# A change to a kernel

A Trainium2 kernel in raw Bass. Each change is traced through the code before it is run; then its result is given, and at the end why.

## The inputs

From the reference program:

~~~python
kernel_name = 'mk_flamingo_gated_d2_seqx_r8_74a391'
~~~

The reference program's inputs, by name, type and shape:

~~~text
x: float32 [8, 128, 128]
ctx_1024: float32 [8, 120, 128]
g_xattn: float32 [2]
g_ffn: float32 [2]
L0_xattn_ln_gamma: float32 [128]
L0_xattn_ln_beta: float32 [128]
L0_xattn_w_q: float32 [128, 1024]
L0_xattn_w_kv: float32 [128, 2048]
L0_xattn_w_out: float32 [1024, 128]
L0_xattn_b_out: float32 [128]
L0_xattn_gate: float32 [1]
L0_ffn_gate_w: float32 [128, 8]
L0_ffn_gate_b: float32 [8]
L0_ffn_w1: float32 [8, 128, 256]
L0_ffn_b1: float32 [8, 256]
L0_ffn_w2: float32 [8, 256, 128]
L0_ffn_b2: float32 [8, 128]
L1_xattn_Wq: float32 [128, 128]
L1_xattn_bq: float32 [128]
L1_xattn_Wk: float32 [128, 128]
L1_xattn_bk: float32 [128]
L1_xattn_Wv: float32 [128, 128]
L1_xattn_bv: float32 [128]
L1_ffn_Wr1: float32 [128, 32]
L1_ffn_br1: float32 [32]
L1_ffn_Wr2: float32 [32, 8]
L1_ffn_br2: float32 [8]
L1_ffn_Ws1: float32 [128, 512]
L1_ffn_bs1: float32 [512]
L1_ffn_Ws2: float32 [512, 128]
L1_ffn_bs2: float32 [128]
L1_ffn_We1: float32 [8, 128, 512]
L1_ffn_be1: float32 [8, 512]
L1_ffn_We2: float32 [8, 512, 128]
L1_ffn_be2: float32 [8, 128]
~~~

## The kernel

This version passes the check below. Parts that the changes do not touch are left out, as marked.

~~~python
import concourse.bass as bass
from concourse import mybir
from contextlib import ExitStack
F32 = mybir.dt.float32
F32R = mybir.dt.float32r
BF16 = mybir.dt.bfloat16
I32 = mybir.dt.int32
U32 = mybir.dt.uint32
ALU = mybir.AluOpType
ACT = mybir.ActivationFunctionType
AX = mybir.AxisListType.X
BANKS = 8
EPS = 1e-5
def flamingo_kernel(nc: bass.Bass, t, out: bass.AP):
    B, TOK, C = t["x"].shape
    SK = t["ctx_1024"].shape[1]
    INNER = t["L0_xattn_w_q"].shape[1]
    DH = 64
    H = INNER // DH
    CH = INNER // 128
    N = B * TOK
    HALF = N // 2
    HB = B // 2
    KHALF = HB * SK
    SCALE0 = float(DH) ** -0.5
    SCALE1 = float(C) ** -0.5
    E = t["L0_ffn_w1"].shape[0]
    HID0 = t["L0_ffn_w1"].shape[2]
    HC0 = HID0 // 128
    HID1 = t["L1_ffn_We1"].shape[2]
    HC1 = HID1 // 128
    R1 = t["L1_ffn_Wr1"].shape[1]
    HG = 4
    GROUPS = H // HG
    STEPS = B * GROUPS
    TILES = 2 * HALF // 128 + E - 1
    TG = 4
    TGROUPS = -(-TILES // TG)
    SLOTS = TILES * 128
    PAGES = HALF // 128
    RING = 3
    CW = C + 2
    FREE = 1 + 2 * HALF
    def group_tiles(g):
        return range(TG * g, min(TG * (g + 1), TILES))
    LT, LPV, LY = 3, 4, 7
    X0, X0N = "x", "x normed"
    schedule = []
    def expert_units(p):
        return [(1, p, e) for e in range(E)]
    def route_items(n, p):
        return [("logits", n, p), ("top", n, p), ("hot", n, p), ("weights", n, p), ("wT", n, p), ("b2", n, p)]
    def tile_items(lag=2):
        for j in range(TILES + lag):
            if j < TILES:
                if j % TG == TG - 2 and j // TG + 1 < TGROUPS:
                    schedule.append(("gT", j // TG + 1))
                schedule.append(("upt", j))
            if j >= lag:
                schedule.append(("dnt", j - lag))
    def norm_items(n, p):
        return [("stats", n, p), ("xhat", n, p), ("xT", n, p)]
    AHEAD = 7
# ... lines 64 to 66 left out
    unit_at = {unit: u for u, unit in enumerate(units)}
    chunks_of = {1: HC0, 3: HC1}
    def add_units(mine, between):
        rest = list(between)
        def some():
            if rest:
                schedule.extend(rest.pop(0))
        for n, p, e in mine:
            u = unit_at[(n, p, e)]
            schedule.extend(("up", n, p, e, c) for c in range(chunks_of[n]))
            some()
            if u:
                schedule.append(("down", *units[u - 1]))
            some()
        return rest
    def parts_of(unit):
        return [("part", *unit, i) for i in range(HB)]
    def add_second_units(mine, between, last, into_last):
        rest = list(between)
        summed = []
        def some():
            if rest:
                schedule.extend(rest.pop(0))
        for unit in mine:
            schedule.extend(("up", *unit, c) for c in range(0, HC1 // 2))
            if last is not None and last[0] == 1:
                schedule.append(("down", *last))
                last = None
            schedule.extend(summed)
            some()
            schedule.extend(("up", *unit, c) for c in range(HC1 // 2, HC1))
            some()
            if last is not None:
                schedule.extend(parts_of(last)[0:HB // 2])
                some()
                schedule.extend(parts_of(last)[HB // 2:])
                some()
                summed = [("down", *last)]
            last = unit
        schedule.extend(parts_of(last)[0:HB // 2])
        schedule.extend(summed)
        schedule.extend(into_last)
        schedule.extend(parts_of(last)[HB // 2:])
        schedule.append(("down", *last))
        return rest
    def one_by_one(items):
        return [[item] for item in items]
    schedule += [("ctxT", 0), ("split", "w_v", 0), ("split", "w_v", 1), ("ctxT", 1)]
    schedule += [("v0", 0, 0), ("v0", 0, 1), ("stats", X0, 0), ("v0", 1, 0), ("v0", 1, 1)]
    schedule += [("split", "w_k", 0), ("xhat", X0, 0), ("stats", X0, 1), ("v0", 2, 0), ("v0", 2, 1)]
    schedule += [("stats", X0N, 0), ("split", "w_k", 1), ("xhat", X0, 1), ("v0", 3, 0), ("v0", 3, 1)]
    schedule += [("cols",), ("xhat", X0N, 0), ("stats", X0N, 1), ("v0", 4, 0), ("v0", 4, 1)]
    schedule += [("split", "w_q", 0), ("xhat", X0N, 1), ("split", "w_q", 1)]
    schedule += [("v0", b, p) for b in range(5, B) for p in range(2)]
    for c in range(CH):
        schedule += [("k0", c, p) for p in range(2)]
        schedule += {3: [("xT", 0, 0)], 4: [("xT", 0, 1)], 7: [("xbias", 0)]}.get(c, [])
    schedule += [("q0", c, 0) for c in range(CH)]
    for c in range(CH):
        schedule += [("attend", c), ("q0", c, 1)]
        if c >= 4 and c % 2 == 0:
            schedule.append(("split", "w1", (c - 4) // 2))
    first_done = HB * GROUPS - 1 + LY + 1
    early = first_done - 5
    ahead = {early: ("stats", 1, (0, HB // 2)), early + 1: ("xhat", 1, (0, HB // 2))}
    spaced = dict(zip((0, 1, 4, 7, 8, 9, 10, 12), [("stats", 1, (HB // 2, HB)), ("xhat", 1, (HB // 2, HB)),
                                                   ("xT", 1, 0), *route_items(1, 0)[:-1]]))
    tail = expert_units(0)[:3]
    for i in range(CH, STEPS + LY):
        schedule.append(("attend", i))
        if 4 <= i < 4 + 2 * E and i % 2 == 0:
            schedule.append(("split", "w1", (i - 4) // 2))
        if i in ahead:
            schedule.append(ahead[i])
        if i - first_done in spaced:
            schedule.append(spaced[i - first_done])
        if i in (STEPS, STEPS + 2, STEPS + 4):
            add_units([tail.pop(0)], [])
    n_tail = 3 - len(tail)
    def with_gaps(items, after):
        return [part for item in items for part in ([[item], []] if item[0] in after else [[item]])]
    attend1 = {p: with_gaps(norm_items(2, p) + [("q1", p), ("s1", p), ("s1exp", p), ("pT1", p), ("o1", p)], ("xhat",))
               for p in range(2)}
    into_ff1 = [[("stats", 3, 0)], [("xhat", 3, 0)], [], [], [("xT", 3, 0)], [("r1", 0)],
                [("xbias", 3, 0), ("logits", 3, 0), ("lexp", 3, 0)]]
    splits = [("split", "we1", i) for i in range(E + 1)]
    rest = add_units(expert_units(0)[n_tail:], [[("stats", 1, 1), ("b2", 1, 0)]] + one_by_one(
        [("xhat", 1, 1), ("k1", 0), ("xT", 1, 1), ("logits", 1, 1), ("top", 1, 1), ("v1", 0),
         ("hot", 1, 1), ("weights", 1, 1), ("k1", 1), ("v1", 1), ("wT", 1, 1), ("b2", 1, 1)]))
    chain = [[]] + attend1[0] + into_ff1
    chain = [(rest[k] if k < len(rest) else []) + items for k, items in enumerate(chain)]
    chain = [splits[k:k + 1] + items for k, items in enumerate(chain)]
    chain[0] = [("consts",)] + chain[0]
    rest = add_units(expert_units(1), chain)
    scatters = [("scatter", i) for i in range(HB)]
    rest = [[("stats", 2, 1)], sum(rest, []), [("xhat", 2, 1)], [("xT", 2, 1)], [("q1", 1)],
            [("s1", 1), ("s1exp", 1)], [("top", 3, 0), ("tau", 0)], [("hot", 3, 0), ("weights", 3, 0)], [("pT1", 1)],
            [("wT", 3, 0), ("o1", 1), ("stats", 3, 1)],
            [], [("xhat", 3, 1), ("b2", 3, 0)], [("xT", 3, 1)], [("r1", 1)],
            [("logits", 3, 1), ("lexp", 3, 1), ("xbias", 3, 1)], [("top", 3, 1), ("hot", 3, 1)], [],
            [("rank",), *scatters],
            [("tiles",)], [("pages",)], [("tau", 1)], [("weights", 3, 1)],
            [("wT", 3, 1), ("bias",)], [("b2", 3, 1)]]
    rest = add_second_units(ahead_of_tiles, rest, units[unit_at[ahead_of_tiles[0]] - 1], [("gT", 0)])
    for items in rest:
        schedule.extend(items)
    tile_items()
    add_second_units(behind_tiles, [], None, [])
    schedule.insert(-1, ("comb",))
    def by_scalar(item):
        return item[0] == "v0" or item[2] == 1 or (item[0] == "q0" and item[1] % 2 == 1)
    def part_key(item):
        _, n, p, e, i = item
        return ("down2" if (n, p, e) == units[-1] and i >= HB // 2 else "down", n, p, e)
    fill_at = {}
    fills_of_bank = [0] * BANKS
    def plan(key, bank):
        fill_at[key] = (bank, fills_of_bank[bank])
        fills_of_bank[bank] += 1
    FILLS = ("ctxT", "cols", "v0", "k0", "xT", "q0", "logits", "wT", "b2", "k1", "v1", "q1", "s1", "pT1", "o1",
             "r1", "up", "rank", "bias", "gT", "upt")
    S0_BANKS = (0, 1, 5, 7)
    turn = downs = 0
    step = -1
    for item in schedule:
        if item[0] in FILLS and 0 <= step < STEPS + LY - 1:
            spare = (4, 6) if item[0] == "q0" else (0, 1) if item[0] == "up" else (6,)
            plan(item, spare[turn % len(spare)])
            turn += 1
        elif item[0] in FILLS:
            plan(item, turn % 6)
            turn += 1
        elif item[0] == "dnt" or (item[0] == "down" and item[1] == 1):
            plan(item, 6 + downs % 2)
            downs += 1
        elif item[0] == "part" and (item[4] == 0 or item[1:] == (*units[-1], HB // 2)):
            plan(part_key(item), 6 + downs % 2)
            downs += 1
        elif item[0] == "attend":
            i = step = item[1]
            if i < STEPS and i % 2 == 0:
                plan(("s0", i), S0_BANKS[i % 4])
                plan(("s0", i + 1), S0_BANKS[i % 4 + 1])
            if 0 <= i - LT < STEPS:
                plan(("pT0", i - LT), 2 + i % 2)
            if 0 <= i - LPV < STEPS and (i - LPV) % 2:
                plan(("o0", i - LPV), 4)
            if 0 <= i - LY < STEPS and (i - LY) % GROUPS == GROUPS - 1:
                plan(("y0", (i - LY) // GROUPS), 6)
    with ExitStack() as ctx:
        def sb(name, shape, dt=F32):
            return ctx.enter_context(nc.sbuf_tensor(f"{name}_sb", shape, dt))
        def sem(name):
            return ctx.enter_context(nc.semaphore(name))
        bank = [ctx.enter_context(nc.psum_tensor(f"bank{i}", [128, 512], F32)) for i in range(BANKS)]
        bank_full = [sem(f"bank_full{i}") for i in range(BANKS)]
        bank_read = [sem(f"bank_read{i}") for i in range(BANKS)]
        def ps(key):
            return bank[fill_at[key][0]]
        def full(key):
            return bank_full[fill_at[key][0]]
        def read(key):
            return bank_read[fill_at[key][0]]
        def wait_full(eng, key):
            b, n = fill_at[key]
            eng.wait_ge(bank_full[b], n + 1)
        def wait_read(eng, key):
            b, n = fill_at[key]
            eng.wait_ge(bank_read[b], n + 1)
        def open_bank(eng, key):
            b, n = fill_at[key]
            if n:
                eng.wait_ge(bank_read[b], n)
            return bank[b]
        x = sb("x", [128, B, C])
        ctx_tok = sb("ctx_tok", [SK, B, C])
        ctxT = sb("ctxT", [C, B * SK])
        xnT_hi, xnT_lo = sb("xnT_hi", [C, N], F32R), sb("xnT_lo", [C, N], F32R)
        xhat_wide = sb("xhat", [128, B, CW])
        xhat = xhat_wide[:, :, 0:C]
        xnT = sb("xnT", [C, N])
        w_q = sb("w_q", [C, INNER])
        w_kv = sb("w_kv", [C, 2 * INNER])
        w_out = sb("w_out", [128, CH, C])
        w1 = sb("w1", [C, E, HID0])
        w2 = sb("w2", [128, E, HC0, C])
        with ExitStack() as turn1:
            def sb1(name, shape, dt=F32):
                return turn1.enter_context(nc.sbuf_tensor(f"{name}_sb", shape, dt))
            w_q_hi, w_q_lo = sb1("w_q_hi", [C, INNER], F32R), sb1("w_q_lo", [C, INNER], F32R)
        we2 = sb("we2", [128, E + 1, HC1, C])
        wqkv1 = sb("wqkv1", [C, 3, C])
        gate_w = sb("gate_w", [C, E])
        wr1 = sb("wr1", [C, R1])
        wr2 = sb("wr2", [R1, E])
        b2_0 = sb("b2_0", [E, C])
        b2_1 = sb("b2_1", [E, C])
        ROW_B1, ROW_BE1, ROW_BS1 = 0, E * HC0, E * HC0 + E * HC1
        ROW_G = ROW_BS1 + HC1
        ROWS = ROW_G + 5
        col_rows_all = sb("col_rows", [128, CW])
        col_rows, zero_rows = col_rows_all[0:ROWS, 0:128], col_rows_all[64:128]
        cols = sb("cols", [128, ROWS])
        GAMMA, BETA, BQ, BK, BR1 = range(ROW_G, ROW_G + 5)
        b_out_row = sb("b_out_row", [128, C])
        bv_row = sb("bv_row", [SK, C])
        bs2_row = sb("bs2_row", [128, C])
        gate_b_row = sb("gate_b_row", [128, E])
        br2_row = sb("br2_row", [128, E])
        gates = sb("gates", [128, 5])
        tanhs = sb("tanhs", [128, 5])
        gA = sb("gA", [128, 1])
        ident = sb("ident", [128, 128])
        iota_e = sb("iota_e", [128, E])
        minus_half = sb("minus_half", [128, B])
        stats = sb("stats", [128, B, 6])
        mv = sb("mv", [128, B, 2])
        veps = sb("veps", [128, B])
        rstd = sb("rstd", [128, B])
        logits = sb("logits", [128, B, E])
        probs = sb("probs", [128, B, E])
        small = sb("small", [128, B])
        small2 = sb("small2", [128, B])
        psum1 = sb("psum1", [128, B])
        top = sb("top", [128, B, 8])
        top_at = sb("top_at", [128, B, 8], U32)
        top_atf = sb("top_atf", [128, B, 8])
        topw = sb("topw", [128, B, 2])
        wts = sb("wts", [128, B, E])
        wtsT = ctx_tok[0:E, :, :].rearrange("p b c -> p (b c)")
        with ExitStack() as turn1:
            ctxT_hi, ctxT_lo = sb1("ctxT_hi", [C, B * SK], F32R), sb1("ctxT_lo", [C, B * SK], F32R)
        with ExitStack() as turn1:
            w1_hi, w1_lo = sb1("w1_hi", [C, E, HID0], F32R), sb1("w1_lo", [C, E, HID0], F32R)
        w1_after = sb("w1_after", [C, 2 * E * HID0])
        hot = sb("hot", [128, 2, B, E])
        hotw = sb("hotw", [128, 2, HB, E])
        pT0_all = sb("pT0", [128, 2, HG, 128])
        pT0_own = pT0_all[0:SK]
        p0_ring = sb("p0", [128, 4, HG, SK])
        negmax = sb("negmax", [128, 2, HG])
        sum0 = sb("sum0", [128, 2, HG])
        recip0 = sb("recip0", [128, 2, HG])
        p0 = [p0_ring[:, (i + 2) % 4] for i in range(4)]
        with ExitStack() as turn1:
            w_v_hi, w_v_lo = sb1("w_v_hi", [C, INNER], F32R), sb1("w_v_lo", [C, INNER], F32R)
            w_k_hi, w_k_lo = sb1("w_k_hi", [C, INNER], F32R), sb1("w_k_lo", [C, INNER], F32R)
        with ExitStack() as turn1:
            qT = sb1("qT", [128, CH, N])
            kT = sb1("kT", [128, CH, B * SK])
            v0 = sb1("v0", [SK, B, H, DH])
        we1 = sb("we1", [C, E + 1, HID1])
        we1_hi, we1_lo = sb("we1_hi", [C, E + 1, HID1], F32R), sb("we1_lo", [C, E + 1, HID1], F32R)
        be1 = sb("be1", [E, HID1])
        before_m = sb("before_m", [128, 128], BF16)
        ones_m = sb("ones_m", [128, 128], BF16)
        lower_e = sb("lower_e", [128, E, E])
        iota_j = sb("iota_j", [128, TILES])
        iota_p = sb("iota_p", [128, 1])
        filled = sb("filled", [128, PAGES])
        sel = sb("sel", [128, HB + 1, E], BF16)
        more = sb("more", [128, E, PAGES])
        tiles_of = sb("tiles_of", [128, E])
        lowers = sb("lowers", [128, E, E])
        start_of = sb("start_of", [128, E])
        slot_of = sb("slot_of", [128, HB, E])
        slot_k = sb("slot_k", [128, 2, HB, E])
        slot_f = sb("slot_f", [128, 2, HB])
        slots = sb("slots", [128, 2, HB], I32)
        targets = sb("targets", [128, TILES], I32)
        target_f = sb("target_f", [128, TILES])
        second = sb("second", [128, TILES])
        pad_f = sb("pad_f", [128, TILES])
        free_row = sb("free_row", [128, TILES])
        skipped = sb("skipped", [128, E])
        page_of = sb("page_of", [128, TILES], I32)
        page_f = sb("page_f", [128, TILES])
        past = sb("past", [128, TILES, E])
        tile_ef = sb("tile_ef", [128, TILES])
        tile_e = sb("tile_e", [128, TILES], I32)
        tile_hot = sb("tile_hot", [E, TILES])
        bias_t = sb("bias_t", [128, HC1, TILES])
        comb_w = sb("comb_w", [128, HB, 2])
        hT = sb("hT", [128, 2, HC1, HALF])
        q1T = sb("q1T", [C, N])
        k1T = sb("k1T", [C, B * SK])
        v1 = sb("v1", [SK, B, C])
        r1T = sb("r1T", [R1, N])
        p1 = p0_ring[:].rearrange("p r h k -> p (r h) k")[:, 0:B, :]
        pT1 = w_out[0:SK]
        oT = w_kv[:, :].rearrange("p (r c q) -> p r c q", r=2, q=128)
        def w1_tile(j):
            per = E * HID0 // HID1
            if j < per:
                return w1[:].rearrange("p e h -> p (e h)")[:, HID1 * j:HID1 * (j + 1)]
            if j < 2 * per:
                return w2[:].rearrange("p e k c -> p (e k c)")[:, HID1 * (j - per):HID1 * (j - per + 1)]
            return w1_after[:, HID1 * (j - 2 * per):HID1 * (j - 2 * per + 1)]
        x_rows_wide = w_kv[:, 0:TILES * CW].rearrange("p (j c) -> p j c", c=CW)
# ... lines 366 to 370 left out
        xs_hbm = nc.dram_tensor("xs_hbm", (E * HALF + 128, CW), F32).ap()
        ys_hbm = nc.dram_tensor("ys_hbm", (FREE + SLOTS, C), F32).ap()
# ... lines 373 to 375 left out
        parts = {
            "w_v": (w_kv[:, INNER:], w_v_hi[:], w_v_lo[:]),
            "w_k": (w_kv[:, 0:INNER], w_k_hi[:], w_k_lo[:]),
            "w_q": (w_q[:], w_q_hi[:], w_q_lo[:]),
            "w1": tuple(w[:].rearrange("p e h -> p (e h)") for w in (w1, w1_hi, w1_lo)),
            "we1": tuple(w[:].rearrange("p e h -> p (e h)") for w in (we1, we1_hi, we1_lo)),
        }
        loaded = {}
        for name in ("ctx_0", "ctx_1", "x", "w_v", "w_k", "w_q", "w_out", "cols", "w1", "w2", "we1", "we2", "wqkv1",
                     "router", "rows", "b_out", "gates", "be1", "xs_clear"):
            loaded[name] = sem(f"loaded_{name}")
# ... lines 387 to 416 left out
        sel_ready = sem("sel_ready")
        tile_e_ready = sem("tile_e_ready")
        tile_e_map = sem("tile_e_map")
        tile_hot_ready = sem("tile_hot_ready")
        slots_ready = sem("slots_ready")
        targets_ready = sem("targets_ready")
        returned = sem("returned")
        def split_cols(name, i):
            width = HID0 if name == "w1" else 512
            return slice(width * i, width * (i + 1))
        def half_of(p):
            if isinstance(p, tuple):
                return slice(*p)
            return slice(HB * p, HB * (p + 1))
        def bcast_rows(src, rows):
            return src.rearrange("(a n) -> a n", a=1).partition_broadcast(rows)
        block = ctx.enter_context(nc.Block())
        LOAD_COUNT = {"cols": 8, "rows": 4, "gates": 3, "router": 5, "wqkv1": 3, "we1": 2, "we2": 2}
        def wait_loaded(eng, name):
            eng.wait_ge(loaded[name], 16 * LOAD_COUNT.get(name, 1))
        row = lambda v: v.rearrange("(a n) -> a n", a=1)
        @block.sync
        def _(sp):
            def load(dst, src, name):
                sp.dma_start(dst, src).then_inc(loaded[name], 16)
            load(ctx_tok[:, 0:HB], t["ctx_1024"][0:HB].rearrange("b s c -> s b c"), "ctx_0")
            load(w_kv[:, INNER:], t["L0_xattn_w_kv"][:, INNER:], "w_v")
            load(ctx_tok[:, HB:B], t["ctx_1024"][HB:B].rearrange("b s c -> s b c"), "ctx_1")
            load(x[:], t["x"].rearrange("b s c -> s b c"), "x")
            load(w_kv[:, 0:INNER], t["L0_xattn_w_kv"][:, 0:INNER], "w_k")
            load(w_q[:], t["L0_xattn_w_q"], "w_q")
            sp.wait_ge(zeroed, 1)
            load(col_rows[ROW_B1:ROW_BE1, :], t["L0_ffn_b1"].rearrange("e (k p) -> (e k) p", p=128), "cols")
            load(col_rows[ROW_BE1:ROW_BS1, :], t["L1_ffn_be1"].rearrange("e (k p) -> (e k) p", p=128), "cols")
            load(col_rows[ROW_BS1:ROW_G, :], t["L1_ffn_bs1"].rearrange("(k p) -> k p", p=128), "cols")
            load(col_rows[GAMMA:GAMMA + 1, :], row(t["L0_xattn_ln_gamma"]), "cols")
            load(col_rows[BETA:BETA + 1, :], row(t["L0_xattn_ln_beta"]), "cols")
            load(col_rows[BQ:BQ + 1, :], row(t["L1_xattn_bq"]), "cols")
            load(col_rows[BK:BK + 1, :], row(t["L1_xattn_bk"]), "cols")
            load(col_rows[BR1:BR1 + 1, 0:R1], row(t["L1_ffn_br1"]), "cols")
            load(gates[:, 0:2], bcast_rows(t["g_xattn"], 128), "gates")
            load(gates[:, 2:4], bcast_rows(t["g_ffn"], 128), "gates")
            load(gates[:, 4:5], bcast_rows(t["L0_xattn_gate"], 128), "gates")
            load(b_out_row[:], bcast_rows(t["L0_xattn_b_out"], 128), "b_out")
            load(w_out[:], t["L0_xattn_w_out"].rearrange("(k p) c -> p k c", p=128), "w_out")
            load(w1[:], t["L0_ffn_w1"].rearrange("e c h -> c e h"), "w1")
            load(w2[:], t["L0_ffn_w2"].rearrange("e (k p) c -> p e k c", p=128), "w2")
            wait_full(sp, ("q0", CH - 1, 1))
            load(we2[:, 0:E], t["L1_ffn_We2"].rearrange("e (k p) c -> p e k c", p=128), "we2")
            load(we2[:, E], t["L1_ffn_Ws2"].rearrange("(k p) c -> p k c", p=128), "we2")
            load(xs_hbm.rearrange("(j s) c -> s j c", s=64),
                 zero_rows.unsqueeze(1).broadcast_to([64, E * HALF // 64 + 2, CW]), "xs_clear")
            wait_full(sp, ("s0", STEPS - 1))
            wait_full(sp, ("o0", STEPS - 1))
            load(we1[:, 0, :], t["L1_ffn_Ws1"], "we1")
            load(we1[:, 1:], t["L1_ffn_We1"].rearrange("e c h -> c e h"), "we1")
            load(be1[:], t["L1_ffn_be1"], "be1")
            e_regs = [ctx.enter_context(sp.register(f"w1_of_tile{j}")) for j in range(TILES)]
            page_regs = [ctx.enter_context(sp.register(f"page_of_tile{j}")) for j in range(TILES)]
            sp.wait_ge(tile_e_ready, 1)
            sp.reg_load(e_regs, tile_e[0:1, :])
            sp.reg_load(page_regs, page_of[0:1, :])
            wait_read(sp, ("down", 1, 1, E - 1))
            def load_w1(js):
                for j in js:
                    e = sp.snap(e_regs[j], min_val=0, max_val=E - 1)
                    sp.dma_start(w1_tile(j), t["L1_ffn_We1"][bass.ds(e, 1), :, :].rearrange("a c h -> (a c) h")) \
                        .then_inc(w1_landed[j], 16)
            load_w1(range(0, TG))
            sp.wait_ge(scattered, 16 * 2 * HB)
            pages = xs_hbm.rearrange("(j s) c -> j s c", s=128)
            for g in range(TGROUPS):
                for j in group_tiles(g):
                    page = sp.snap(page_regs[j], min_val=0, max_val=E * PAGES)
                    sp.dma_start(x_rows_wide[:, j, :], pages[bass.ds(page, 1), :, :].rearrange("a s c -> (a s) c")) \
                        .then_inc(xs_landed[j], 16)
                load_w1(range(TG * (g + 1), min(TG * (g + 2), TILES)))
            sp.wait_ge(returned, 16 * TILES)
            for i in range(HB):
                for k in range(2):
                    at = HALF * k + 1 + 128 * i
                    sp.dma_start(y_of[:, k, i, :], ys_hbm[at:at + 128, :]).then_inc(gathered[i], 16)
            for i, b in enumerate([*range(HB, B), *range(0, HB, 2)]):
                sp.wait_ge(x_ready, i + 1 if b >= HB else HB + b + 1)
                sp.dma_start(out[b], x[:, b, :]).then_inc(stored, 16)
            sp.wait_ge(stored, 16 * B)
        @block.gpsimd
        def _(pool):
            nc.gpsimd.memset(col_rows_all[:], 0.0).then_inc(zeroed, 1)
            nc.gpsimd.memset(ident[:], 0.0).then_inc(pool_chain, 1)
            pool.wait_ge(pool_chain, 1)
            nc.gpsimd.affine_select(out=ident[:], in_=ident[:], compare_op=ALU.not_equal, fill=1.0,
                                    base=0, pattern=[[-1, 128]], channel_multiplier=1).then_inc(ident_ready, 1)
            nc.gpsimd.memset(minus_half[:], -0.5).then_inc(consts_ready, 1)
            for e in range(E):
                nc.gpsimd.memset(iota_e[:, e:e + 1], float(e)).then_inc(consts_ready, 1)
            pool.wait_ge(consts_ready, E + 1)
            def load(dst, src, name):
                pool.dma_start(dst, src).then_inc(loaded[name], 16)
# ... lines 516 to 530 left out
            for item in schedule:
# ... lines 532 to 571 left out
                elif item[0] == "scatter":
                    i = item[1]
                    if i == 0:
                        pool.wait_ge(slots_ready, 1)
                        pool.wait_ge(loaded["xs_clear"], 16)
                    else:
                        pool.wait_ge(scattered, 16 * 2 * i)
                    for k in range(2):
# ... lines 580 to 599 left out
        def _(act):
            def copy_out(key, dst, src):
                wait_full(act, key)
                nc.scalar.copy(dst, src).then_inc(read(key), 1)
            shifted = biases1 = 0
            gates_done = False
            for item in schedule:
                kind = item[0]
                if kind == "split":
# ... lines 609 to 612 left out
                    nc.scalar.copy(hi[:, at], raw[:, at]).then_inc(hi_ready, 1)
                elif kind == "v0":
                    _, b, p = item
                    copy_out(item, v0[:, b, H // 2 * p:H // 2 * (p + 1), 0:DH],
                             ps(item)[0:SK, :].rearrange("p (h d) -> p h d", d=DH))
                elif kind == "k0" and item[2] == 1:
# ... lines 619 to 622 left out
                    copy_out(item, kT[:, item[1], KHALF:2 * KHALF], ps(item)[:, 0:KHALF])
                elif kind == "q0" and by_scalar(item):
                    _, c, p = item
                    wait_full(act, item)
                    nc.scalar.mul(qT[:, c, HALF * p:HALF * (p + 1)], ps(item)[:, :], SCALE0).then_inc(read(item), 1)
                elif kind == "attend":
# ... lines 629 to 636 left out
                    if 0 <= j < STEPS and j % 2:
                        b, half = j // GROUPS, (j % GROUPS) // 2
                        if b >= 2:
                            wait_full(act, ("y0", b - 2))
                        copy_out(("o0", j), oT[:, b % 2, half * CH // 2:(half + 1) * CH // 2, :],
                                 ps(("o0", j))[:, :].rearrange("p (c q) -> p c q", q=128))
                    if i < STEPS and i % 2 == 0:
# ... lines 644 to 664 left out
                elif kind == "s1exp":
# ... lines 666 to 669 left out
                    for i, b in enumerate(range(HB * p, HB * (p + 1))):
                        nc.scalar.activation(p1[:, b, :], ps(key)[:, SK * i:SK * (i + 1)], ACT.Exp,
                                             bias=small[:, b:b + 1], accum_out=psum1[:, b:b + 1]) \
                            .then_inc(read(key) if i == HB - 1 else probs1_ready, 1)
                elif kind == "up":
                    _, n, p, e, c = item
                    u = unit_at[(n, p, e)]
# ... lines 677 to 679 left out
                    if n == 1:
                        col = ROW_B1 + e * HC0 + c
                    else:
                        col = (ROW_BE1 + e * HC1 if e < E else ROW_BS1) + c
                    nc.scalar.activation(hT[:, u % 2, c, :], ps(item)[:, :], ACT.Relu if n == 1 else ACT.Silu,
                                         bias=cols[:, col:col + 1]).then_inc(read(item), 1)
                elif kind == "upt":
# ... lines 687 to 700 left out
        def _(dve):
            chain = [0]
            def link(ins):
                chain[0] += 1
                ins.then_inc(dve_chain, 1)
                dve.wait_ge(dve_chain, chain[0])
            def copy_out(key, dst, src):
                wait_full(dve, key)
                nc.vector.tensor_copy(dst, src).then_inc(read(key), 1)
            def split_two(raw, hi, lo, signal):
                link(nc.vector.tensor_copy(hi, raw))
                nc.vector.tensor_tensor(lo, raw, hi.bitcast(F32), ALU.subtract).then_inc(signal, 1)
            def attend(i):
                if i < STEPS:
# ... lines 715 to 719 left out
                    if i % 2:
                        nc.vector.tensor_reduce(negmax[:, 1, :], s, AX, ALU.max, negate=True).then_inc(bias0_ready, 1)
                    else:
                        link(nc.vector.tensor_reduce(negmax[:, 0, :], s, AX, ALU.max))
                        if i >= 4:
# ... lines 725 to 728 left out
                if 0 <= j < STEPS:
                    if j % 2:
                        wait_read(dve, ("s0", j))
                    else:
                        dve.wait_ge(exps0_ready, j // 2 + 1)
                    link(nc.vector.tensor_reduce(sum0[:, j % 2, :], p0[j % 4], AX, ALU.add))
# ... lines 735 to 751 left out
            for item in schedule:
                kind = item[0]
                if kind == "ctxT":
                    at = slice(KHALF * item[1], KHALF * (item[1] + 1))
                    copy_out(item, ctxT[:, at], ps(item)[:, 0:KHALF])
                    wait_read(dve, item)
                    split_two(ctxT[:, at], ctxT_hi[:, at], ctxT_lo[:, at], ctx_split)
                    if item[1] == 1:
                        wait_loaded(dve, "x")
# ... lines 761 to 770 left out
                elif kind == "k0" and item[2] == 0:
                    copy_out(item, kT[:, item[1], 0:KHALF], ps(item)[:, 0:KHALF])
                elif kind == "q0" and not by_scalar(item):
                    wait_full(dve, item)
                    nc.vector.tensor_scalar(qT[:, item[1], 0:HALF], ps(item)[:, :], SCALE0, None, ALU.mult) \
                        .then_inc(read(item), 1)
                elif kind == "stats":
                    _, n, p = item
                    src = xhat if n == X0N else x
                    bs = half_of(p)
                    for b in range(bs.start, bs.stop):
# ... lines 782 to 787 left out
                elif kind == "xhat":
                    _, n, p = item
                    src = xhat if n == X0N else x
                    norms += 1
                    dve.wait_ge(rstd_ready, norms)
# ... lines 793 to 795 left out
                    if n == X0:
                        link(last)
                    else:
                        last.then_inc(xhat_ready, 1)
                elif kind == "xT":
# ... lines 801 to 803 left out
                    if n == 0:
                        wait_read(dve, ("cols",))
                        nc.vector.tensor_scalar(dst, ps(item)[:, :], cols[:, GAMMA:GAMMA + 1],
                                                cols[:, BETA:BETA + 1], ALU.mult, ALU.add).then_inc(read(item), 1)
                    else:
                        nc.vector.tensor_copy(dst, ps(item)[:, :]).then_inc(read(item), 1)
                    if n in split_turn:
# ... lines 811 to 813 left out
                elif kind == "xbias":
                    if item[1] == 0:
# ... lines 816 to 818 left out
                        bias, gate, bs = b_out_row, gA[:, 0:1], slice(0, B)
                    else:
                        wait_loaded(dve, "rows")
                        bias, gate, bs = bs2_row, tanhs[:, 3:4], half_of(item[2])
# ... lines 823 to 827 left out
                elif kind == "logits":
                    _, n, p = item
                    bs = half_of(p)
                    lg = ps(item)[:, 0:HB * E].rearrange("p (b e) -> p b e", e=E)
                    bias = (gate_b_row if n == 1 else br2_row)[:].unsqueeze(1).broadcast_to([128, HB, E])
                    wait_full(dve, item)
                    nc.vector.tensor_tensor(logits[:, bs], lg, bias, ALU.add).then_inc(read(item), 1)
# ... lines 835 to 871 left out
                elif kind == "weights":
                    _, n, p = item
                    bs = half_of(p)
                    gate = tanhs[:, 2:3] if n == 1 else tanhs[:, 3:4]
                    if n == 3:
                        exps += 1
# ... lines 878 to 881 left out
                        if p == 1:
                            nc.vector.tensor_scalar(comb_w[:], topw[:, bs, :], gate, None, ALU.mult)
                    tw = topw if n == 3 else top
                    for k in range(2):
                        last = nc.vector.tensor_tensor(hotw[:, k], hot[:, k, bs],
# ... lines 887 to 1015 left out
                elif kind == "down":
                    _, n, p, e = item
                    wait_full(dve, item)
                    for i, b in enumerate(range(HB * p, HB * (p + 1))):
                        key = part_key(("part", n, p, e, i)) if n == 3 else item
                        if key != item and i == HB // 2:
                            wait_full(dve, key)
                        w = wts[:, b, e:e + 1] if e < E else tanhs[:, 3:4]
                        last = nc.vector.scalar_tensor_tensor(out=x[:, b, :], in0=ps(key)[:, C * i:C * (i + 1)],
                                                              scalar=w, in1=x[:, b, :], op0=ALU.mult, op1=ALU.add)
# ... lines 1026 to 1031 left out
        def _(pe):
            def attend(i):
                if i < STEPS and i % 2 == 0:
                    b, g = i // GROUPS, i % GROUPS
                    dst = [open_bank(pe, ("s0", i)), open_bank(pe, ("s0", i + 1))]
                    for j in range(HG):
                        c = (g // 2) * HG + j
                        if b % HB == 0:
                            wait_read(pe, ("q0", c, b // HB))
                            wait_read(pe, ("k0", c, b // HB))
                        for odd in range(2):
# ... lines 1043 to 1057 left out
                if 0 <= m < STEPS and m % 2:
# ... lines 1059 to 1063 left out
                    if half == 0:
                        wait_read(pe, ("v0", b, 0))
                        wait_read(pe, ("v0", b, 1))
                    for j in range(HG):
                        for odd in range(2):
                            last = nc.tensor.matmul(dst[DH * odd:DH * (odd + 1), 128 * j:128 * (j + 1)],
                                                    v0[:, b, 2 * (half * HG + j) + odd, :],
                                                    pT0[(m - 1 + odd) % 4][:, j, :], start=True, stop=True)
                    last.then_inc(full(key), 1)
                m = i - LY
                if 0 <= m < STEPS and m % GROUPS == GROUPS - 1:
# ... lines 1075 to 1080 left out
                    wait_read(pe, ("o0", m - 2))
                    for c in range(CH):
                        last = nc.tensor.matmul(dst[:, 0:C], oT[:, b % 2, c, :], w_out[:, c, :],
                                                start=(c == 0), stop=(c == CH - 1))
                    last.then_inc(full(key), 1)
            seen = set()
            def first(name):
                if name not in seen:
                    seen.add(name)
                    wait_loaded(pe, name)
            def product(dst, lhsT, rhs, cols_l, cols_r):
                (lh, ll), (rh, rl) = lhsT, rhs
                nc.tensor.matmul(dst, lh[:, cols_l], rl[:, cols_r], start=True, stop=False)
                nc.tensor.matmul(dst, lh[:, cols_l], rh[:, cols_r], start=False, stop=False)
                return nc.tensor.matmul(dst, ll[:, cols_l], rh[:, cols_r], start=False, stop=True)
            ctx_parts = (ctxT_hi, ctxT_lo)
            xn_parts = (xnT_hi, xnT_lo)
            xhats = weight_sets = 0
# ... lines 1099 to 1101 left out
            for item in schedule:
# ... lines 1103 to 1109 left out
                if kind == "part":
                    _, n, p, e, i = item
                    key = part_key(item)
                    if i == 0 or (i == HB // 2 and key[0] == "down2"):
                        open_bank(pe, key)
                        first("we2")
                        for c in range(HC1):
                            wait_read(pe, ("up", n, p, e, c))
                    for c in range(HC1):
                        last = nc.tensor.matmul(ps(key)[:, C * i:C * (i + 1)],
# ... lines 1120 to 1132 left out
                elif kind == "cols":
                    first("cols")
                    last = nc.tensor.transpose(dst[:, 0:ROWS], col_rows, ident[0:ROWS, 0:ROWS])
                elif kind == "v0":
                    _, b, p = item
                    first("w_v")
                    wait_read(pe, ("ctxT", b // HB))
                    if b < 2:
                        last = nc.tensor.matmul(dst[0:SK, :], ctxT[:, SK * b:SK * (b + 1)],
                                                w_kv[:, INNER + 512 * p:INNER + 512 * (p + 1)],
                                                start=True, stop=True)
                    else:
                        pe.wait_ge(lo_ready_dve, p + 1)
                        pe.wait_ge(ctx_split, b // HB + 1)
# ... lines 1147 to 1154 left out
                elif kind == "xT":
                    _, n, p = item
                    pe.wait_ge(xhat_ready, xhats)
                    for i in range(HB):
                        last = nc.tensor.transpose(dst[:, 128 * i:128 * (i + 1)], xhat[:, HB * p + i, :], ident[:])
                elif kind == "q0":
                    _, c, p = item
                    first("w_q")
# ... lines 1163 to 1166 left out
                elif kind == "logits":
                    _, n, p = item
                    first("router")
                    wait_read(pe, ("xT", n, p) if n == 1 else ("r1", p))
                    src, w = (xnT, gate_w) if n == 1 else (r1T, wr2)
                    for i in range(HB):
                        b = HB * p + i
# ... lines 1174 to 1181 left out
                elif kind == "b2":
                    _, n, p = item
                    wait_read(pe, ("wT", n, p))
                    for i in range(HB):
                        b = HB * p + i
                        last = nc.tensor.matmul(dst[:, C * i:C * (i + 1)], wtsT[:, 128 * b:128 * (b + 1)],
                                                (b2_0 if n == 1 else b2_1)[:], start=True, stop=True)
                elif kind == "k1":
                    p = item[1]
# ... lines 1191 to 1212 left out
                elif kind == "pT1":
                    for i in range(HB):
                        if i < HB - 1:
                            probs1 += 1
                            pe.wait_ge(probs1_ready, probs1)
                        else:
                            wait_read(pe, ("s1", item[1]))
                        last = nc.tensor.transpose(dst[0:SK, 128 * i:128 * (i + 1)], p1[:, HB * item[1] + i, :],
# ... lines 1221 to 1229 left out
                elif kind == "r1":
# ... lines 1231 to 1233 left out
                    last = nc.tensor.matmul(dst[0:R1, :], wr1[:], xnT[:, HALF * p:HALF * (p + 1)],
                                            start=True, stop=True)
                elif kind == "up":
                    _, n, p, e, c = item
                    pe.wait_ge(x_split, split_turn[n] + p + 1)
                    if n == 1:
                        pe.wait_ge(lo_ready_pool, 4 + e + 1)
                        at = HID0 * e + 128 * c
                    else:
                        i = (e + 1) % (E + 1)
                        pe.wait_ge(lo_ready_pool, 4 + E + i + 1)
                        at = HID1 * i + 128 * c
                    last = product(dst[:, :], parts["w1" if n == 1 else "we1"][1:], xn_parts, slice(at, at + 128),
                                   slice(HALF * p, HALF * (p + 1)))
                elif kind == "rank":
# ... lines 1249 to 1285 left out
                elif kind == "down":
                    _, n, p, e = item
                    first("w2")
                    chunks = chunks_of[n]
                    for c in range(chunks):
                        wait_read(pe, ("up", n, p, e, c))
                    slot = unit_at[(n, p, e)] % 2
                    for i in range(HB):
                        for c in range(chunks):
                            last = nc.tensor.matmul(dst[:, C * i:C * (i + 1)], hT[:, slot, c, 128 * i:128 * (i + 1)],
                                                    w2[:, e, c, :], start=(c == 0), stop=(c == chunks - 1))
                last.then_inc(full(item), 1)
_OUT = ((8, 128, 128), "float32")
def kernel(**inputs):
    import numpy as _np
    import concourse.bacc as _bacc
    from concourse import mybir as _mybir
    from concourse.bass_utils import run_bass_kernel_spmd as _run
    nc = _bacc.Bacc("TRN2", target_bir_lowering=False, num_devices=1)
    arrays, tensors = {}, {}
    for name, value in inputs.items():
        a = _np.ascontiguousarray(value)
        arrays[f"in_{name}"] = a
        tensors[name] = nc.dram_tensor(f"in_{name}", a.shape, _mybir.dt.from_np(a.dtype),
                                       kind="ExternalInput").ap()
    out = nc.dram_tensor("out_0", _OUT[0], _mybir.dt.from_np(_np.dtype(_OUT[1])), kind="ExternalOutput").ap()
# ... lines 1312 to 1315 left out
~~~

## The check

Each version is built for the chip and then run in the instruction-level simulator with its race detector on. The run must end, and the outputs must be finite and agree with the reference within bounds. A version can fail by a data race, a semaphore race, a deadlock, NaN or inf, wrong values, a read of memory that it has not written, or a refusal by the build. The simulator fills memory that was never written with NaN and refuses most reads of bytes that still belong to an earlier tile.

## Change 1, to the kernel above

~~~diff
--- before.py
+++ after.py
@@ -117,7 +117,7 @@
     schedule += [("stats", X0N, 0), ("split", "w_k", 1), ("xhat", X0, 1), ("v0", 3, 0), ("v0", 3, 1)]
     schedule += [("cols",), ("xhat", X0N, 0), ("stats", X0N, 1), ("v0", 4, 0), ("v0", 4, 1)]
     schedule += [("split", "w_q", 0), ("xhat", X0N, 1), ("split", "w_q", 1)]
-    schedule += [("v0", b, p) for b in range(5, B) for p in range(2)]
+    late_values = [("v0", b, p) for b in range(5, B) for p in range(2)]
     for c in range(CH):
         schedule += [("k0", c, p) for p in range(2)]
         schedule += {3: [("xT", 0, 0)], 4: [("xT", 0, 1)], 7: [("xbias", 0)]}.get(c, [])
@@ -134,6 +134,8 @@
     tail = expert_units(0)[:3]
     for i in range(CH, STEPS + LY):
         schedule.append(("attend", i))
+        if late_values:
+            schedule.append(late_values.pop(0))
         if 4 <= i < 4 + 2 * E and i % 2 == 0:
             schedule.append(("split", "w1", (i - 4) // 2))
         if i in ahead:
@@ -190,7 +192,7 @@
     step = -1
     for item in schedule:
         if item[0] in FILLS and 0 <= step < STEPS + LY - 1:
-            spare = (4, 6) if item[0] == "q0" else (0, 1) if item[0] == "up" else (6,)
+            spare = (4, 6) if item[0] in ("q0", "v0") else (0, 1) if item[0] == "up" else (6,)
             plan(item, spare[turn % len(spare)])
             turn += 1
         elif item[0] in FILLS:
@@ -254,6 +256,7 @@
             def sb1(name, shape, dt=F32):
                 return turn1.enter_context(nc.sbuf_tensor(f"{name}_sb", shape, dt))
             w_q_hi, w_q_lo = sb1("w_q_hi", [C, INNER], F32R), sb1("w_q_lo", [C, INNER], F32R)
+            w_v_hi, w_v_lo = sb1("w_v_hi", [C, INNER], F32R), sb1("w_v_lo", [C, INNER], F32R)
         we2 = sb("we2", [128, E + 1, HC1, C])
         wqkv1 = sb("wqkv1", [C, 3, C])
         gate_w = sb("gate_w", [C, E])
@@ -309,7 +312,6 @@
         recip0 = sb("recip0", [128, 2, HG])
         p0 = [p0_ring[:, (i + 2) % 4] for i in range(4)]
         with ExitStack() as turn1:
-            w_v_hi, w_v_lo = sb1("w_v_hi", [C, INNER], F32R), sb1("w_v_lo", [C, INNER], F32R)
             w_k_hi, w_k_lo = sb1("w_k_hi", [C, INNER], F32R), sb1("w_k_lo", [C, INNER], F32R)
         with ExitStack() as turn1:
             qT = sb1("qT", [128, CH, N])
@@ -462,6 +464,7 @@
             load(w1[:], t["L0_ffn_w1"].rearrange("e c h -> c e h"), "w1")
             load(w2[:], t["L0_ffn_w2"].rearrange("e (k p) c -> p e k c", p=128), "w2")
             wait_full(sp, ("q0", CH - 1, 1))
+            wait_full(sp, ("v0", B - 1, 1))
             load(we2[:, 0:E], t["L1_ffn_We2"].rearrange("e (k p) c -> p e k c", p=128), "we2")
             load(we2[:, E], t["L1_ffn_Ws2"].rearrange("(k p) c -> p k c", p=128), "we2")
             load(xs_hbm.rearrange("(j s) c -> s j c", s=64),
~~~

### Trace

1. The diff, in order.
 - Schedule: `late_values` holds the six `v0` items for b=5,6,7, no longer queued before `k0`.
 - Loop `i in range(CH, ...)`: one is popped after each of attend 8 to 13, ahead of any `split w1` of that step.
 - Planner: `v0` inside the steps takes spare banks (4, 6).
 - Allocation: `w_v_hi/lo` leave the block below `qT` and join `w_q_hi/lo`, under `we2`.
 - Sync queue: an added `wait_full` on `("v0", B-1, 1)` before the `we2` loads.

2. Shapes. `INNER`=1024 fits `CH`=8, `STEPS`=32, `GROUPS`=4. `we1` splits are 512 wide for E+1 items, so HID1=512 and HC1=4. `zero_rows` starts at 64, so ROWS fits 64. The schedule's list lengths (17 chain entries for 2E slots) suit E=8, HID0=256, ROWS=57. Below, SK=64 is tried first, then 128.

3. Does `we2` cover the moved tiles? `w_q_hi, w_q_lo, w_v_hi, w_v_lo` take 4 x 4096 = 16384 B. `we2` is 9*4*128*4 = 18432 B. Every moved byte lies in `we2`, whose load waits for q0(7,1) and v0(7,1) full, hence for the last PE reads. Small tiles such as `wqkv1` start beyond it. This overlay closes.

4. Does `w_k_hi/lo`, now 8 KiB lower, collide with `qT`? It lies under `qT` c=0 and 1. `qT` writes follow `wait_full` of a q0 item, and all `k0` matmuls precede q0 on PE. The Trainium skill states that matmuls complete in program order. Closed.

5. Bank counts. Fills before attend 0: 2 ctxT, 10 v0, 1 cols, 16 k0, 2 xT, 8 q0 = 39. Removing six leaves both `turn % 6` and `turn % 2` unchanged for what follows, and after step 13 the total is restored. q0(6,1) has turn 45, bank 6; q0(7,1) 46, bank 4; v0(5,0) 47, bank 6; v0(5,1) 48, bank 4; v0(6,0) 49, bank 6; v0(6,1) 50, bank 4; v0(7,0) bank 6; v0(7,1) bank 4.

6. Can these fills block? v0(5,1) at step 9 waits for the `o0(5)` read, the same relation as q0(7,1) behind `o0(3)` at step 7. v0(6,0) follows `y0(0)` in bank 6 at step 10; that reader's lines are left out. Consumers need b=5 only at m=21, step 25. No cycle shows in printed lines.

7. What else do late v0 matmuls read? For b>=2 PE waits `lo_ready_dve` and `ctx_split`, then uses `ctx_parts = (ctxT_hi, ctxT_lo)`. Those live in a `with ExitStack() as turn1` that closes at once; the next block allocates `w1_hi, w1_lo` from the same address. Who writes there, and when?

8. `split w1` runs at c=4 (i=0), c=6 (i=1), then steps 8, 10 (i=2, 3). ACT executes `nc.scalar.copy(hi[:, at], raw[:, at])`, 256 columns = 1024 B each. With SK=64, `ctxT_hi` is bytes 0..2047 and `ctxT_lo` 2048..4095. v0(5) needs hi bytes 1280..1535, which split 1 overwrites at step 6. v0(5,0) is issued at step 8. b=6 and 7 (1536..2047) are in the same piece. Split 3 at step 10 also covers their lo parts, 3584..4095.
 With SK=128, b=5 hi is 2560..3071, inside split 2 of step 8, behind v0(5,0) but ahead of v0(5,1); b=6,7 lie in split 3, again too early for most.

9. Is it an unordered race or a settled overwrite? PE q0(7,1) on bank 4 waits for the `o0(3)` read. That fill exists only from step 7, so ACT copies it after split 1 of step 6, and ACT is FIFO. Thus split 1 finishes before v0(5,0). For split 3: ACT copies v0(6,0) before it, and v0(6,1) waits in bank 4 for the `o0(7)` read, made at step 11 or later. Both sides are ordered; the bytes are simply `w1`.

10. The ACT split's waits (lines 609 to 612) are left out. A wait on v0(7,1) there would deadlock at step 4, but nothing printed shows it. The printed `ctx_split` wait counts only the original production and does not protect the data.

11. Forecast: the most certain fault is that values for batches 5 to 7 are computed from high parts of `w1` instead of context. These are finite numbers, entering attention, `y0` and routing. Wrong values should be the first failure; a hidden guard causing deadlock, or a race report, is less likely.

Verdict before the run: it gives wrong values (chance of passing: 4 in 100).

### Result

The version read memory that it had not written, or went out of bounds.

~~~text
RuntimeError: Attempt to read data for sbuf tensor ctxT_hi_sb (id: 56) accessed memory that's potentially conflicting with
  - w1_hi_sb (line 257, 
~~~

## Trying a fix

Steps 7 and 8 found it: the message's `ctxT_hi_sb` (id 56) is read by late `v0` matmuls after `w1_hi_sb` took its bytes; the message is cut there. `late_values` set it off. Both context parts need bytes untouched until `v0(7,1)`; behind `v0` costs least space.

~~~diff
--- before.py
+++ after.py
@@ -299,6 +299,4 @@
         wtsT = ctx_tok[0:E, :, :].rearrange("p b c -> p (b c)")
         with ExitStack() as turn1:
-            ctxT_hi, ctxT_lo = sb1("ctxT_hi", [C, B * SK], F32R), sb1("ctxT_lo", [C, B * SK], F32R)
-        with ExitStack() as turn1:
             w1_hi, w1_lo = sb1("w1_hi", [C, E, HID0], F32R), sb1("w1_lo", [C, E, HID0], F32R)
         w1_after = sb("w1_after", [C, 2 * E * HID0])
@@ -318,4 +316,5 @@
             kT = sb1("kT", [128, CH, B * SK])
             v0 = sb1("v0", [SK, B, H, DH])
+            ctxT_hi, ctxT_lo = sb1("ctxT_hi", [C, B * SK], F32R), sb1("ctxT_lo", [C, B * SK], F32R)
         we1 = sb("we1", [C, E + 1, HID1])
         we1_hi, we1_lo = sb("we1_hi", [C, E + 1, HID1], F32R), sb("we1_lo", [C, E + 1, HID1], F32R)
~~~

With SK=64 the parts add 4096 B to a block of 81920 B, while the tiles reusing that block need about 92000 B, so the peak should stay. The bytes then fall near `q1T`, `k1T` and `v1`, filled after the steps. Layout is a small risk; a larger one is a hidden deadlock: `v0(6,0)` shares bank 6 with `y0(0)` at step 10, and the reader's lines are left out. Chance of passing: 66 in 100.

The patched version was refused by the build.

~~~text
AssertionError: ran out of SBUF while allocating tensor ctxT_hi_sb (dt.float32r[128, 960]); need 3840B, have 32B (base=229312, top=229344)
  line 1314, in kernel: flamingo_kernel(nc, tensors, out)
  line 318, in flamingo_kernel: ctxT_hi, ctxT_lo = sb1("ctxT_hi", [C, B * SK], F32R), sb1("ctxT_lo", [C, B * SK], F32R)
  line 257, in sb1: return turn1.enter_context(nc.sbuf_tensor(f"{name}_sb", shape, dt))
~~~

### A second try, on top of the first

The first cause stands; its patch fell short. `ctxT_hi_sb` is [128, 960], so SK is 120, not 64: each part takes 3840 B, and only 32 B are left behind `v0` (base 229312, top 229344). The block with `kT` is the peak, so no added tile fits there. Both parts, 7680 B, need bytes below it that stay idle through step 13. The dimensions used so far give `w2` 8*2*128*4 = 8192 B, and its first printed reader is a `down` matmul after the steps. Its load can follow the added wait on `v0(7,1)`. The room left under `we2` is only 2048 B. A second hold-up is likely: `v0(6,0)` waits for the bank 6 read of `y0(0)`, whose reader, in left-out lines, may run a step later. Bank 4 avoids it.

~~~diff
--- before.py
+++ after.py
@@ -193,5 +193,5 @@
     for item in schedule:
         if item[0] in FILLS and 0 <= step < STEPS + LY - 1:
-            spare = (4, 6) if item[0] in ("q0", "v0") else (0, 1) if item[0] == "up" else (6,)
+            spare = (4, 6) if item[0] == "q0" else (4,) if item[0] == "v0" else (0, 1) if item[0] == "up" else (6,)
             plan(item, spare[turn % len(spare)])
             turn += 1
@@ -252,8 +252,10 @@
         w_out = sb("w_out", [128, CH, C])
         w1 = sb("w1", [C, E, HID0])
-        w2 = sb("w2", [128, E, HC0, C])
         with ExitStack() as turn1:
             def sb1(name, shape, dt=F32):
                 return turn1.enter_context(nc.sbuf_tensor(f"{name}_sb", shape, dt))
+            ctxT_hi, ctxT_lo = sb1("ctxT_hi", [C, B * SK], F32R), sb1("ctxT_lo", [C, B * SK], F32R)
+        w2 = sb("w2", [128, E, HC0, C])
+        with ExitStack() as turn1:
             w_q_hi, w_q_lo = sb1("w_q_hi", [C, INNER], F32R), sb1("w_q_lo", [C, INNER], F32R)
             w_v_hi, w_v_lo = sb1("w_v_hi", [C, INNER], F32R), sb1("w_v_lo", [C, INNER], F32R)
@@ -316,5 +318,4 @@
             kT = sb1("kT", [128, CH, B * SK])
             v0 = sb1("v0", [SK, B, H, DH])
-            ctxT_hi, ctxT_lo = sb1("ctxT_hi", [C, B * SK], F32R), sb1("ctxT_lo", [C, B * SK], F32R)
         we1 = sb("we1", [C, E + 1, HID1])
         we1_hi, we1_lo = sb("we1_hi", [C, E + 1, HID1], F32R), sb("we1_lo", [C, E + 1, HID1], F32R)
@@ -462,7 +463,7 @@
             load(w_out[:], t["L0_xattn_w_out"].rearrange("(k p) c -> p k c", p=128), "w_out")
             load(w1[:], t["L0_ffn_w1"].rearrange("e c h -> c e h"), "w1")
-            load(w2[:], t["L0_ffn_w2"].rearrange("e (k p) c -> p e k c", p=128), "w2")
             wait_full(sp, ("q0", CH - 1, 1))
             wait_full(sp, ("v0", B - 1, 1))
+            load(w2[:], t["L0_ffn_w2"].rearrange("e (k p) c -> p e k c", p=128), "w2")
             load(we2[:, 0:E], t["L1_ffn_We2"].rearrange("e (k p) c -> p e k c", p=128), "we2")
             load(we2[:, E], t["L1_ffn_Ws2"].rearrange("(k p) c -> p k c", p=128), "we2")
~~~

The parts lie wholly inside `w2`, whose load now follows their last PE read, so the peak returns to its former size. On bank 4 each late `v0` waits at worst for an `o0` read of its own step, as `q0(7,1)` already does behind `o0(3)`, and ACT copies both in order. The left-out lines could still hold another early wait or alias of `w2`; that risk seems moderate. Chance of passing: 80 in 100.

The patched version passed the check.

The run confirms that the context parts can lie under `w2` once its load waits for `v0(7,1)`. This cures the fault (not run on a chip) and keeps the later values. It gives up the earlier `w2` load. The bank 4 hunk rests on a guess at the left-out reader of `y0(0)`. No run showed that deadlock, so its need is unproven. The first try's "SK=64" was false, and so were the sizes of 4096 B and 81920 B taken from it, "the peak should stay" and "costs least space": its run found SK 120 and no room.

## Why change 1 failed

The check's text decides the case: most reads of bytes that still belong to an earlier tile are refused.

With SK 120 each batch takes 480 bytes, so `ctxT_hi` for b=5 is bytes 2400 to 2879. Piece 2 of the `w1` split, queued at step 8 behind `("v0", 5, 0)`, writes bytes 2048 to 3071 of the same range. The first refused read is therefore likely that of `("v0", 5, 1)` at step 9. Batch 6 starts in piece 2 and ends in piece 3; batch 7 lies wholly in piece 3.

Before the change every `v0` stood ahead of `k0` and of the first `w1` split, and that order protected the overlay.

A chip would be harmed too (not run). `("v0", 5, 1)` waits for the `o0(5)` read in bank 4, which ScalarE makes after split 2; the Trainium skill's PSUM page calls its queue strict FIFO. PE would then multiply pieces of `w1`.

The trace in hindsight. Steps 7 to 9 reached the cause. Step 11 went wrong: "Wrong values should be the first failure". It assumed that an ordered overwrite reaches the output comparison. The two closed `turn1` blocks give the bytes two names, so a read under the old name is refused at the matmul, before any output exists. Step 9 had already written "the bytes are simply `w1`", which is this case.

The bank counts of step 5 hold on recount. The byte ranges of step 8 do not, since SK is 120: neither 64 nor 128 was right, though the 128 case names the right piece and the right item for b=5. Its claim that split 3 covers lo parts is false as well: at SK 120 the lo parts of b=5 to 7 are bytes 6240 to 7679 of the range, in pieces 6 and 7, which are queued at steps 16 and 18, after the last late `v0`. Step 11 also took in too much, since `("v0", 5, 0)` reads its high part before piece 2 is written. The deadlock that step 10 considered did not come first, and the patched version has none. It moves the late values to bank 4 alone, so its run does not settle the question of step 6 about bank 6.

To carry over. When reads are moved later in a kernel whose tiles reuse addresses, list every operand of the moved instructions, not only the relocated ones, and find the first write under the other name. If the checker tracks tile ownership, most such reads fail there and not as wrong values.
